# A change to a kernel

A Trainium2 kernel in raw Bass. Each change is traced through the code before it is run; then its result is given, and at the end why.

## The inputs

From the reference program:

~~~python
kernel_name = 'mk_lm_tower_d2_tok_ids256_r4_2b14bd'
~~~

The reference program's inputs, by name, type and shape:

~~~text
x: int32 [16, 1024]
itok_BS_0_255: int32 [16, 1024]
itok_BS_0_511: int32 [16, 1024]
itok_BS_0_127: int32 [16, 1024]
itok_BS_0_63: int32 [16, 1024]
itok_BS_0_3: int32 [16, 1024]
L0_tok_E_et: float32 [64, 16]
L0_tok_E_fc: float32 [64, 16]
L0_tok_E_sc: float32 [128, 16]
L0_tok_E_of: float32 [128, 16]
L0_tok_E_tt: float32 [64, 16]
L0_tok_E_rc: float32 [4, 16]
L0_tok_W: float32 [64, 96]
L0_tok_b: float32 [64]
L0_tok_gamma: float32 [64]
L0_tok_beta: float32 [64]
L0_attn_Wq: float32 [64, 64]
L0_attn_Wkv: float32 [128, 64]
L0_attn_Wproj: float32 [64, 64]
L0_attn_bproj: float32 [64]
L0_ffn_W1: float32 [64, 256]
L0_ffn_b1: float32 [256]
L0_ffn_Wg: float32 [256, 8]
L0_ffn_bg: float32 [8]
L0_ffn_Wd: float32 [8, 256, 64]
L0_ffn_bd: float32 [8, 64]
L1_attn_WQ: float32 [64, 512]
L1_attn_WK: float32 [64, 512]
L1_attn_WV: float32 [64, 512]
L1_attn_Wout: float32 [512, 64]
L1_attn_bout: float32 [64]
L1_ffn_hl_w: float32 [4, 16, 64]
L1_ffn_hl_b: float32 [4, 16]
L1_ffn_wq: float32 [4, 4, 16, 16]
L1_ffn_wk: float32 [4, 16, 16]
L1_ffn_wv: float32 [4, 16, 16]
L1_ffn_gate_w: float32 [4, 4, 64]
L1_ffn_gate_b: float32 [4, 4]
L1_ffn_ln_g: float32 [16]
L1_ffn_ln_b: float32 [16]
L1_ffn_fc1_w: float32 [16, 16]
L1_ffn_fc1_b: float32 [16]
L1_ffn_fc2_w: float32 [16, 16]
L1_ffn_fc2_b: float32 [16]
L1_ffn_fnorm_g: float32 [16]
L1_ffn_fnorm_b: float32 [16]
L1_ffn_fgate_w: float32 [4, 64]
~~~

## The kernel

This version passes the check below. Parts that the changes do not touch are left out, as marked.

~~~python
from contextlib import ExitStack
import numpy as np
import concourse.bass as bass
from concourse import mybir
F32 = mybir.dt.float32
BF16 = mybir.dt.bfloat16
FP16 = mybir.dt.float16
I32 = mybir.dt.int32
ACT = mybir.ActivationFunctionType
ALU = mybir.AluOpType
X = mybir.AxisListType.X
XY = mybir.AxisListType.XY
ds = bass.ds
P = 128
S = 1024
T = S // P
HALF = 512
# ... lines 18 to 21 left out
NH, NE, D = 4, 4, 16
# ... lines 23 to 30 left out
def load_weights(k, nc, a):
# ... lines 32 to 64 left out
    k.gq = sb("gq", [C + 1, NH, NE, SLOTS, D], F32)
    k.gk = sb("gk", [C + 1, NH, SLOTS, D], F32)
    k.gsv = sb("gsv", [C + 1, 2 * C], F32)
    k.gatew = sb("gatew", [P, NH, NE, NE * D], F32)
    k.gateb = sb("gateb", [P, NH, NE], F32)
# ... lines 70 to 75 left out
    k.part = sb("part", [P, 4], F32)
# ... lines 77 to 142 left out
    for n in range(NH):
        at = slice(n * D, n * D + D)
# ... lines 145 to 164 left out
def constants(k, nc):
    c = k.sem("const")
    with nc.Block() as block:
        @block.gpsimd
        def _(pool):
            n = 0
            def link(ins):
                nonlocal n
                n += 1
                ins.then_inc(c, 1)
                pool.wait_ge(c, n)
# ... lines 176 to 179 left out
            link(pool.affine_select(out=k.ident[:], in_=k.ident[:], pattern=[[-1, P]], compare_op=ALU.not_equal,
# ... lines 181 to 204 left out
            ):
                link(pool.affine_select(out=view, in_=view, pattern=pattern, compare_op=ALU.not_equal,
# ... lines 207 to 214 left out
            link(pool.memset(k.part[:], 0.0))
            link(pool.memset(k.part[64:128, 0:1], 1.0))
            link(pool.memset(k.part[96:128, 1:2], 1.0))
            for x, v in ((16, 1.0), (32, 0.0), (48, 1.0), (64, 0.0), (80, 1.0), (96, 0.0)):
                cut(k.part[:, 2:3], x, v)
            for x, v in ((48, 1.0), (64, 0.0)):
                cut(k.part[:, 3:4], x, v)
            link(pool.memset(k.gq[:], 0.0))
            link(pool.memset(k.gk[:], 0.0))
PREPARE = (
    ["abs_sum", "abs_all", "scale", "scale_eps", "inverse", "ratio", "above", "below", "sign", "ternary",
# ... lines 226 to 228 left out
    + ["part1", "rest1", "part2", "rest2", "part3"]
# ... lines 230 to 237 left out
def prepare(k, nc):
# ... lines 239 to 244 left out
    with nc.Block() as block:
# ... lines 246 to 293 left out
        def _(dve):
# ... lines 295 to 309 left out
            ts("scale", col[:, 1:2], ps[0][0:C, 0:1], 1.0 / (C * VR), None, ALU.mult)
# ... lines 311 to 327 left out
            copy("part2", k.tab3[:, :, 1], k.tabr[:])
# ... lines 329 to 370 left out
            for n in range(NH):
                q = ps[0][0:C + 1, 0:C].rearrange("p (e o) -> p e o", e=NE)
                for x, s0, s1 in (("a", 0, 2), ("b", 3, 6), ("c", 7, 8)):
                    copy(f"gq_{x}{n}", k.gq[:, n, :, s0:s1], q.unsqueeze(2).to_broadcast([C + 1, NE, s1 - s0, D]))
# ... lines 375 to 413 left out
def root(act, st, eps, size, var_ready, std_ready, turn):
    act.wait_ge(var_ready, turn + 1)
    act.activation(st[:, 2], st[:, 1], ACT.Sqrt, bias=eps, scale=1.0 / size).then_inc(std_ready, 1)
def layer0(k, nc, a):
    NB = k.NB
    ps = k.bank
    with ExitStack() as ctx:
# ... lines 421 to 485 left out
        with nc.Block() as block:
            @block.sync
            def _(sp):
                with sp.Fori(0, NB) as b:
                    sp.wait_ge(s.done, b + 1)
                    for j, name in enumerate(k.id_names):
# ... lines 492 to 499 left out
            def _(act):
                with act.Fori(0, NB) as b:
# ... lines 502 to 504 left out
                    for j in range(2):
                        act.activation(xT[:, j * HALF:(j + 1) * HALF], ps[j][0:C, :], ACT.Copy).then_inc(s.xT_ready, 1)
# ... lines 507 to 512 left out
                    for j in range(2):
                        act.activation(xT[:, j * HALF:(j + 1) * HALF], ps[j][0:C, :], ACT.Copy).then_inc(s.xT_f, 1)
# ... lines 515 to 523 left out
                    for j in range(2):
                        act.activation(k.xa[:, ds(b * S + j * HALF, HALF)], ps[j][:], ACT.Copy).then_inc(s.hi_done, 1)
# ... lines 526 to 686 left out
A_TASKS = (
# ... lines 688 to 694 left out
    (("row", 0),),
# ... lines 696 to 699 left out
NEXT = ("q", "k", "v", "max", "row")
NPB = 4
def attention1(k, nc):
# ... lines 703 to 705 left out
    with ExitStack() as ctx:
# ... lines 707 to 727 left out
        s.taken = k.sem("a1_taken")
# ... lines 729 to 734 left out
        TAKEN = {t: j for j, t in enumerate(A_LIST)}
        def listed(slot):
            j = sum(len(x) for x in A_TASKS[:slot])
            return [(j + i, *t) for i, t in enumerate(A_TASKS[slot])]
# ... lines 739 to 749 left out
        with nc.Block() as block:
# ... lines 751 to 762 left out
            def _(act):
                def split_q(par, n, j, c):
                    act.wait_ge(s.task, A_N * n + j + 1)
                    cols = slice(c * HALF, (c + 1) * HALF)
                    act.activation(qa[:, par, cols], ps[A_BANKS[j % 3]], ACT.Copy).then_inc(s.split, 1)
                    act.activation(qb[0:C, par, cols], ps[A_BANKS[j % 3]][0:C], ACT.Copy).then_inc(s.split, 1)
                def split_k(par, n, j, c):
                    act.wait_ge(s.task, A_N * n + j + 1)
                    act.activation(ka[:, par, c * HALF:(c + 1) * HALF], ps[A_BANKS[j % 3]], ACT.Copy)\
# ... lines 772 to 778 left out
                def head(par, g, first, last):
                    for kt in range(T):
# ... lines 781 to 787 left out
                        act.activation(prob[:, kt % NPB], k.psum[:, 2 * (kt % 2):2 * (kt % 2) + 2].rearrange("p b n -> p (b n)"),
                                       ACT.Exp, scale=k.escale[:]).then_inc(s.exp, 1)
# ... lines 790 to 797 left out
                def copy_out(par, g):
                    act.wait_ge(s.pv, T * (g + 1))
                    act.activation(un[:, par], ps[6], ACT.Copy).then_inc(s.copied, 1)
# ... lines 801 to 803 left out
            def _(pe):
                def task(par, n, j, kind, c, skip=False):
                    bank = ps[A_BANKS[j % 3]]
                    if skip:
                        if not (isinstance(n, int) and A_N * n + j == 0):
# ... lines 809 to 811 left out
                    if not (isinstance(n, int) and n == 0 and j < 3):
                        pe.wait_ge(s.taken, A_N * n + j - 2)
# ... lines 814 to 828 left out
                    elif kind == "max":
                        if c == 0:
                            pe.wait_ge(s.taken, A_N * n + TAKEN["k", 1] + 1)
                        last = pe.matmul(bank, lhsT=qa[:, par, (c // 2) * P:(c // 2 + 1) * P],
                                         rhs=ka[:, par, (c % 2) * HALF:(c % 2 + 1) * HALF], start=True, stop=True)
                    elif kind == "row":
# ... lines 835 to 851 left out
                def score(par, g, kt, first):
                    if kt == 0:
                        pe.wait_ge(s.taken, A_N * (g + 1))
                    if kt >= 2 or not first:
                        pe.wait_ge(s.exp, T * g + kt - 1)
                    keys = slice(kt * P, (kt + 1) * P)
                    for half in range(2):
                        bank = ps[2 * (kt % 2) + half]
                        cols = slice(half * HALF, (half + 1) * HALF)
# ... lines 861 to 863 left out
                def values(par, g, kt):
                    pe.wait_ge(s.exp, T * g + kt + 1)
                    if kt == 0 and not (isinstance(g, int) and g == 0):
                        pe.wait_ge(s.copied, g)
                    for half in range(2):
                        last = pe.matmul(ps[6][half * C:(half + 1) * C], lhsT=v[:, par, kt],
                                         rhs=prob[:, kt % NPB, half * HALF:(half + 1) * HALF],
                                         start=(kt == 0), stop=(kt == T - 1), skip_group_check=True)
                    last.then_inc(s.pv, 1)
                def head(par, g, first, last):
                    for kt in range(T):
# ... lines 875 to 878 left out
                        if kt:
                            values(par, g, kt - 1)
                        elif not first:
                            values(1 - par, g - 1, T - 1)
# ... lines 883 to 886 left out
                values(1, heads - 1, T - 1)
                for j, kind in ((0, "den"), (1, "out")):
                    task(1, heads + 1, j, kind, 0)
            @block.vector
            def _(dve):
                def task(par, n, j, kind, c, link, skip=False):
                    bank = ps[A_BANKS[j % 3]]
                    if skip:
                        if not (isinstance(n, int) and A_N * n + j == 0):
                            dve.wait_ge(s.taken, A_N * n + j)
                        dve.sem_inc(s.taken, 1)
                        return
                    dve.wait_ge(s.task, A_N * n + j + 1)
                    cols = slice(c * HALF, (c + 1) * HALF)
                    if kind == "q":
                        dve.wait_ge(s.split, 6 * n + 2 * c + 2)
                        dve.tensor_tensor(qa[C:P, par, cols], bank[C:P], qa[C:P, par, cols], ALU.subtract)\
                           .then_inc(s.taken, 1)
                    elif kind == "k":
                        dve.wait_ge(s.split, 6 * n + 5 + c)
                        dve.tensor_tensor(kb[0:C, par, cols], bank[0:C], ka[0:C, par, cols], ALU.subtract)\
                           .then_inc(s.taken, 1)
                    elif kind == "v":
                        dve.tensor_copy(v[:, par].rearrange("p t c -> p (t c)"), bank).then_inc(s.taken, 1)
                    elif kind == "max":
                        dve.tensor_reduce(mp[:, c // 2, c % 2:c % 2 + 1], bank, X, ALU.max).then_inc(s.taken, 1)
                        if c == 2 * T - 1:
                            dve.wait_ge(s.taken, A_N * n + j + 1)
                            link(dve.tensor_reduce(mx[:, 0], mp[:], X, ALU.max))
                            link(dve.tensor_scalar(mx[:, 0], mx[:, 0], -1.0 / MSPAN, None, ALU.mult))
                            link(dve.tensor_copy(mm[:, :, 0], mx[:, 0]))
                            link(dve.tensor_tensor(mm[:, :, 1], mx[:, 0], mm[:, :, 0], ALU.subtract))
                            dve.sem_inc(s.maxima, 1)
                    elif kind == "row":
                        dve.tensor_copy(qb[C:C + 2, par], bank[C:C + 2].bitcast(FP16)).then_inc(s.taken, 1)
                    elif kind == "den":
                        link(dve.reciprocal(inv[:], bank[:, 0:T]))
                        link(dve.tensor_scalar(inv[:], inv[:], k.vscale[:], None, ALU.mult))
                        dve.sem_inc(s.taken, 1)
                    elif kind == "out":
                        b = (n - 2) // HEADS
                        link(dve.tensor_tensor(u[:].rearrange("p (a t) c -> p t a c", a=2),
                                               bank.rearrange("p (t a c) -> p t a c", t=4, a=2),
                                               inv[:].rearrange("p (a t) -> p t a", a=2).unsqueeze(3)
                                               .to_broadcast([P, 4, 2, C]), ALU.mult))
                        dve.sem_inc(s.taken, 1)
                        at = k.h[:, ds(b * T, T), :]
                        link(dve.tensor_tensor(at, at, u[:], ALU.add))
                def tasks(par, n, skipped, steps):
                    for slot in range(T):
                        for j, kind, c in listed(slot):
                            task(par, n, j, kind, c, steps, skip=kind in skipped)
                def prologue():
                    link = Chain(dve, s.d, 0, D_STEPS)
                    tasks(0, 0, ("den", "out"), link)
                    link.fill(dve)
                def head(par, g, first, last):
                    link = Chain(dve, s.d, g + 1, D_STEPS)
                    skipped = (NEXT if last else ()) + (("den", "out") if first else ())
                    tasks(1 - par, g + 1, skipped, link)
                    link.fill(dve)
                for t in (kb,):
                    dve.memset(t[C:C + 2], MSPAN).then_inc(s.start, 1)
                pairs(dve, head, prologue)
                link = Chain(dve, s.d, heads + 1, D_STEPS)
                for j, kind in ((0, "den"), (1, "out")):
                    task(1, heads + 1, j, kind, 0, link)
F_UNITS = [(half, kt, pair) for half in range(2) for kt in range(4 * half + 4) for pair in range(2)]
F_PIECES = (
    ((0, 0, 128, 0), (2, 0, 384, 128)),
    ((1, 0, 256, 0), (5, 512, 256, 256)),
    ((3, 0, 512, 0),),
    ((4, 0, 512, 0),),
    ((4, 512, 128, 0), (6, 512, 384, 128)),
    ((5, 0, 512, 0),),
    ((6, 0, 512, 0),),
    ((7, 0, 512, 0),),
    ((7, 512, 512, 0),),
)
NV = len(F_PIECES)
def f_slots(sequence):
# ... lines 968 to 982 stand in the diff
    return slots
BANKLESS = ("gate", "mix", "sum")
NEXT_F = ("turn", "sv", "k", "q", "max", "row")
def f_numbered(sequence):
    j, out = 0, []
    for slot in f_slots(sequence):
        row = []
        for kind, c in slot:
            row.append((None if kind in BANKLESS else j, kind, c))
            j += kind not in BANKLESS
        out.append(row)
    return out, j
def feedforward1(k, nc):
    NB = k.NB
    ps = k.bank
    lists = [f_numbered(m == NH - 1) for m in range(NH)]
    sizes = [n for _, n in lists]
    TB, L3 = sum(sizes), sizes[3]
    assert TB % len(A_BANKS) == 0
    PIECES = 2 + 2 * NE
    number = [{(kind, c): j for slot in sl for j, kind, c in slot} for sl, _ in lists]
    units = len(F_UNITS)
    groups = units // 2
    with ExitStack() as ctx:
        def sb(name, shape, dt):
            return ctx.enter_context(nc.sbuf_tensor(name, shape, dt))
        hb = sb("f_hb", [P, T, C], F32)
        hT = sb("f_hT", [C + 1, S], F32)
        sv = sb("f_sv", [P, T, 2 * C], F32)
        vh = sb("f_vh", [P, 2, T, 32], F32)
        nz = sb("f_nz", [P, NH, T, D], F32)
        qf = sb("f_qf", [P, 2, NE, S], BF16)
        kf = sb("f_kf", [P, 2, S], BF16)
        p1 = sb("f_p1", [P, 2, HALF], BF16)
        r1 = sb("f_r1", [P, 2, HALF], F32)
        p2 = sb("f_p2", [P, 2, HALF], BF16)
        prob = sb("f_prob", [P, NPB, 2, HALF], F32)
        oc = sb("f_oc", [P, 2, HALF], F32)
        rs = sb("f_rs", [P, 2, 4 * NE], F32)
        o = sb("f_o", [P, 2, 4, NE, D], F32)
        prod = sb("f_prod", [P, 2, 4, NE, NE * D], F32)
        lg = sb("f_lg", [P, 4, NE], F32)
        eg = sb("f_eg", [P, 4, NE], F32)
        gs = sb("f_gs", [P, 2, 4, NE], F32)
        gm = sb("f_gm", [P, 3, 4], F32)
        mp = sb("f_mp", [P, 4, 2], F32)
        mx = sb("f_mx", [P, T], F32)
        mm = sb("f_mm", [P, 2, T, 2], BF16)
        s = Parts()
        s.start = k.sem("f_start")
        s.tokens = k.sem("f_tokens")
        s.task = k.sem("f_task")
        s.taken = k.sem("f_taken")
        s.part1 = k.sem("f_part1")
        s.part2 = k.sem("f_part2")
        s.laid = k.sem("f_laid")
        s.scores = k.sem("f_scores")
        s.exp = k.sem("f_exp")
        s.pv = k.sem("f_pv")
        s.copied = k.sem("f_copied")
        s.maxima = k.sem("f_maxima")
        s.o_ready = k.sem("f_o_ready")
        s.prod_ready = k.sem("f_prod_ready")
        s.lg_ready = k.sem("f_lg_ready")
        s.eg_ready = k.sem("f_eg_ready")
        s.gs_ready = k.sem("f_gs_ready")
        s.mix_ready = k.sem("f_mix_ready")
        s.d = k.sem("f_d")
        D_STEPS = 44
        def base(m, b):
            return TB * b + L3 + sum(sizes[:m])
        def heads(eng, run_list, head):
            run_list(3, 0, -1, False, False)
            def sequence(b, first, last):
                for m in range(NH):
                    head(m, b, first and m == 0, last and m == NH - 1)
            sequence(0, True, False)
            if NB > 2:
                with eng.Fori(1, NB - 1) as b:
                    sequence(b, False, False)
            sequence(NB - 1, False, True)
        def left_out(kind, c, g, first, last):
            if kind in NEXT_F:
                return last
            if isinstance(g, int) and g < 0:
                return True
            return first and c == 1
        with nc.Block() as block:
            @block.gpsimd
            def _(pool):
                def piece(par, g, n):
                    count = PIECES * (g + 1) + n + 1
                    pool.wait_ge(s.part2, count)
                    dst = kf[:, 1 - par, (n % 2) * HALF:(n % 2 + 1) * HALF] if n < 2 else \
                        qf[:, 1 - par, (n - 2) // 2, (n % 2) * HALF:(n % 2 + 1) * HALF]
                    pool.tensor_tensor(dst, r1[:, n % 2], p2[:, n % 2], ALU.subtract).then_inc(s.laid, 1)
                def mixture(m, g, kind, c):
                    mo, go = (m, g) if c == 0 else ((m + 3) % 4, g - 1)
                    if kind == "out":
                        pool.wait_ge(s.o_ready, 2 * go + c + 1)
                        pool.tensor_tensor(
                            prod[:, c], o[:, c].rearrange("p t e d -> p t (e d)").unsqueeze(2)
                            .to_broadcast([P, 4, NE, NE * D]),
                            k.gatew[:, mo].unsqueeze(1).to_broadcast([P, 4, NE, NE * D]), ALU.mult)\
                            .then_inc(s.prod_ready, 1)
                    else:
                        pool.wait_ge(s.gs_ready, 2 * go + c + 1)
                        pool.tensor_tensor(
                            prod[:, c, :, 0].rearrange("p t (e d) -> p t e d", e=NE), o[:, c],
                            gs[:, c].unsqueeze(3).to_broadcast([P, 4, NE, D]), ALU.mult)\
                            .then_inc(s.mix_ready, 1)
                def run_list(m, at, g, first, last):
                    par = m % 2
                    for slot in lists[m][0]:
                        for j, kind, c in slot:
                            if left_out(kind, c, g, first, last):
                                continue
                            if kind in ("k", "q"):
                                piece(par, g, c if kind == "k" else 2 + c)
                            if kind in ("out", "mix"):
                                mixture(m, g, kind, c)
                def head(m, b, first, last):
                    run_list(m, base(m, b), b * NH + m, first, last)
                    if m == 1:
                        tokens(b + 1)
                def tokens(b):
                    if isinstance(b, int) and b == NB:
                        return
                    if not (isinstance(b, int) and b == 0):
                        passed(pool, k.seen, s.task, TB * (b - 1) + 2)
                    pool.tensor_copy(hb[:], k.mixed[:, ds(b * T, T)].rearrange("p t n d -> p t (n d)")).then_inc(s.tokens, 1)
                tokens(0)
                heads(pool, run_list, head)
                for kind in ("out", "mix"):
                    mixture(0, NB * NH, kind, 1)
# ... lines 1118 to 1140 stand in the diff
                        act.wait_ge(s.o_ready, 2 * g + half - 1)
                    act.activation(oc[:, half], ps[6], ACT.Copy).then_inc(s.copied, 1)
                def gates(g, half):
                    act.wait_ge(s.lg_ready, 2 * g + half + 1)
                    act.activation(eg[:], lg[:], ACT.Exp).then_inc(s.eg_ready, 1)
                def run_list(m, at, g, first, last):
                    for u in range(units):
                        run_slot(m, u, at, g, first, last)
                def head(m, b, first, last):
                    g = b * NH + m
                    for u, (half, kt, pair) in enumerate(F_UNITS):
                        off = max(0, kt * P - half * HALF)
                        act.wait_ge(s.scores, units * g + u + 1)
                        if u >= NPB or not first:
                            act.wait_ge(s.pv, groups * g + u // 2 - 1)
                        act.activation(prob[:, u % NPB, :, 0:HALF - off],
# ... lines 1157 to 1167 stand in the diff
                at_static = [(L3 + sum(sizes[:m])) % 3 for m in range(NH)]
                heads(act, run_list, head)
                copy_out(NB * NH - 1, 1)
                gates(NB * NH - 1, 1)
            @block.tensor
            def _(pe):
                at_static = [(L3 + sum(sizes[:m])) % 3 for m in range(NH)]
                def task(m, at, j, kind, c, g, skip):
                    bank = ps[A_BANKS[(at_static[m] + j) % 3]]
                    par = 1 - m % 2
                    n = (m + 1) % NH
                    if skip:
                        if not (isinstance(at, int) and at + j == 0):
                            pe.wait_ge(s.task, at + j)
                        pe.sem_inc(s.task, 1)
                        return
                    if kind == "turn" and not (isinstance(at, int) and at + j < 3):
                        passed(pe, k.seen, s.taken, at + j - 2)
                    elif not (isinstance(at, int) and at + j < 3):
                        pe.wait_ge(s.taken, at + j - 2)
                    if kind == "turn":
                        if c == 0:
                            passed(pe, k.seen, s.tokens, (g + 1) // NH + 1)
                        for t in range(4):
                            last = pe.transpose(bank[0:C, t * P:(t + 1) * P], hb[:, 4 * c + t], k.ident[:])
                    elif kind == "sv":
                        if c == 0:
                            pe.wait_ge(s.taken, at + j)
                        for x, t in enumerate(range(3 * c, min(3 * c + 3, T))):
                            last = pe.matmul(bank[:, x * P:(x + 1) * P], lhsT=hT[:, t * P:(t + 1) * P], rhs=k.gsv[:],
                                             start=(x == 0), stop=True, skip_group_check=True)
                    elif kind in ("k", "q"):
                        cols = slice((c % 2) * HALF, (c % 2 + 1) * HALF)
                        w = k.gk[:, n] if kind == "k" else k.gq[:, n, c // 2]
                        last = pe.matmul(bank, lhsT=w.rearrange("i s d -> i (s d)"), rhs=hT[:, cols], start=True, stop=True)
                    elif kind == "max":
                        e, v = c // NV, c % NV
                        if v == 0:
                            pe.wait_ge(s.laid, PIECES * (g + 1) + 2 + 2 * e + 2)
                        for x, (qt, k0, nk, col) in enumerate(F_PIECES[v]):
                            diagonal = k0 + nk == (qt + 1) * P
                            last = pe.matmul(bank[:, col:col + nk], lhsT=qf[:, par, e, qt * P:(qt + 1) * P],
                                             rhs=kf[:, par, k0:k0 + nk], start=(x == 0), stop=not diagonal,
                                             skip_group_check=True)
                            if diagonal:
                                last = pe.matmul(bank[:, col + nk - P:col + nk], lhsT=k.identb[:], rhs=k.mask_q[:],
                                                 start=False, stop=True, skip_group_check=True)
                    elif kind == "row":
                        pe.wait_ge(s.maxima, NE * (g + 1) + c + 1)
                        for t in range(T):
                            last = pe.transpose(bank[32:34].bitcast(BF16)[:, t * P:(t + 1) * P], mm[:, c % 2, t], k.identb[:])
                    elif kind == "out":
                        gh = g if c == 0 else g - 1
                        pe.wait_ge(s.copied, 2 * gh + c + 1)
                        for t in range(4):
                            last = pe.transpose(bank[:, t * P:(t + 1) * P], oc[:, c, t * P:(t + 1) * P], k.ident[:])
                    last.then_inc(s.task, 1)
                def run_slot(m, u, at, g, first, last, part=slice(None)):
                    for j, kind, c in lists[m][0][u][part]:
                        if j is not None:
                            task(m, at, j, kind, c, g, left_out(kind, c, g, first, last))
                def run_list(m, at, g, first, last):
                    pe.wait_ge(s.start, 4)
                    for u in range(units):
                        run_slot(m, u, at, g, first, last)
                def score(m, g, u, first):
                    half, kt, pair = F_UNITS[u]
                    par = m % 2
                    if u >= 2 or not first:
                        pe.wait_ge(s.exp, units * g + u - 1)
                    off = max(0, kt * P - half * HALF)
                    q0 = half * HALF + off
                    for x in range(2):
                        e = 2 * pair + x
                        bank = ps[2 * (u % 2) + x]
                        diagonal = kt * P >= half * HALF
                        last = pe.matmul(bank[:, 0:HALF - off], lhsT=kf[:, par, kt * P:(kt + 1) * P],
                                         rhs=qf[:, par, e, q0:(half + 1) * HALF], start=True, stop=not diagonal,
                                         skip_group_check=True)
                        if diagonal:
                            last = pe.matmul(bank[:, 0:P], lhsT=k.identb[:], rhs=k.mask_k[:], start=False, stop=True,
                                             skip_group_check=True)
                    last.then_inc(s.scores, 1)
                def values(m, g, grp):
                    half, kt, _ = F_UNITS[2 * grp]
                    par = m % 2
                    off = max(0, kt * P - half * HALF)
                    pe.wait_ge(s.exp, units * g + 2 * grp + 2)
                    if kt == 0 and not (half == 0 and isinstance(g, int) and g == 0):
                        pe.wait_ge(s.copied, 2 * g + half)
                    for e in range(NE):
                        last = pe.matmul(ps[6][32 * e:32 * e + 32, off:HALF], lhsT=vh[:, par, kt],
                                         rhs=prob[:, (2 * grp + e // 2) % NPB, e % 2, 0:HALF - off],
                                         start=(kt == 0), stop=(kt == 4 * half + 3), skip_group_check=True)
                    last.then_inc(s.pv, 1)
                def head(m, b, first, last):
                    g = b * NH + m
                    at = base(m, b)
# ... lines 1266 to 1279 stand in the diff
            @block.vector
            def _(dve):
                at_static = [(L3 + sum(sizes[:m])) % 3 for m in range(NH)]
                def task(m, at, j, kind, c, g, skip, link):
                    par = 1 - m % 2
                    n = (m + 1) % NH
                    if skip:
                        if j is not None:
                            if not (isinstance(at, int) and at + j == 0):
                                dve.wait_ge(s.taken, at + j)
                            dve.sem_inc(s.taken, 1)
                        return
                    if j is not None:
                        bank = ps[A_BANKS[(at_static[m] + j) % 3]]
                        dve.wait_ge(s.task, at + j + 1)
                    mo, go = (m, g) if c == 0 else ((m + 3) % 4, g - 1)
                    if kind == "turn":
                        dve.tensor_copy(hT[0:C, c * HALF:(c + 1) * HALF], bank[0:C]).then_inc(s.taken, 1)
                    elif kind == "sv":
                        t0, t1 = 3 * c, min(3 * c + 3, T)
                        dve.tensor_copy(sv[:, t0:t1], bank[:, 0:(t1 - t0) * P].rearrange("p (t x) -> p t x", x=P))\
                           .then_inc(s.taken, 1)
                    elif kind in ("k", "q"):
                        x = c if kind == "k" else 2 + c
# ... lines 1304 to 1311 stand in the diff
                        dve.tensor_tensor(r1[:, x % 2], bank, p1[:, x % 2], ALU.subtract).then_inc(s.taken, 1)
                    elif kind == "max":
                        e, v = c // NV, c % NV
                        pieces = F_PIECES[v]
                        for x, (qt, k0, nk, col) in enumerate(pieces):
                            to = mx[:, qt:qt + 1] if qt < 4 else mp[:, qt - 4, k0 // HALF:k0 // HALF + 1]
                            ins = dve.tensor_reduce(to, bank[:, col:col + nk], X, ALU.max)
                            if x == len(pieces) - 1:
                                ins.then_inc(s.taken, 1)
                            else:
                                link.mark(ins)
                        if v == NV - 1:
                            dve.wait_ge(s.taken, at + j + 1)
                            link.settle()
                            link(dve.tensor_reduce(mx[:, 4:8], mp[:], X, ALU.max))
                            link(dve.tensor_scalar(mm[:, e % 2, :, 0], mx[:], -1.0, None, ALU.mult))
                            link(dve.scalar_tensor_tensor(mm[:, e % 2, :, 1], mx[:], -1.0, mm[:, e % 2, :, 0],
                                                          ALU.mult, ALU.subtract))
                            dve.sem_inc(s.maxima, 1)
                    elif kind == "row":
                        dve.tensor_copy(qf[32:34, par, c], bank[32:34].bitcast(BF16)).then_inc(s.taken, 1)
                    elif kind == "out":
                        all_ = bank.rearrange("p (g x) -> p g x", x=32)
                        link(dve.reciprocal(rs[:, c], all_[:, :, D]))
                        o_c = o[:, c].rearrange("p t e d -> p (t e) d")
                        link(dve.tensor_tensor(o_c, all_[:, :, 0:D], wide(rs[:, c], D), ALU.mult))
                        link(dve.tensor_tensor(
                            o[:, c], o[:, c], nz[:, mo, 4 * c:4 * c + 4].unsqueeze(2).to_broadcast([P, 4, NE, D]), ALU.mult))
                        dve.sem_inc(s.o_ready, 1)
                        dve.sem_inc(s.taken, 1)
                    elif kind == "gate":
                        dve.wait_ge(s.prod_ready, 2 * go + c + 1)
                        link(dve.tensor_reduce(lg[:], prod[:, c], X, ALU.add))
                        link(dve.tensor_tensor(lg[:], lg[:], rows(k.gateb[:, mo], 4), ALU.add))
                        link(dve.tensor_reduce(gm[:, 0], lg[:], X, ALU.max))
                        dve.tensor_tensor(lg[:], lg[:], wide(gm[:, 0], NE), ALU.subtract).then_inc(s.lg_ready, 1)
                    elif kind == "mix":
                        dve.wait_ge(s.eg_ready, 2 * go + c + 1)
                        link(dve.tensor_reduce(gm[:, 1], eg[:], X, ALU.add))
                        link(dve.reciprocal(gm[:, 2], gm[:, 1]))
                        dve.tensor_tensor(gs[:, c], eg[:], wide(gm[:, 2], NE), ALU.mult).then_inc(s.gs_ready, 1)
                    elif kind == "sum":
                        dve.wait_ge(s.mix_ready, 2 * go + c + 1)
                        bo = go // NH
                        link(dve.tensor_reduce(k.mixed[:, ds(bo * T + 4 * c, 4), mo],
                                               prod[:, c, :, 0].rearrange("p t (e d) -> p t d e", e=NE), X, ALU.add))
                def run_list(m, at, g, first, last):
                    link = Chain(dve, s.d, g + 1, D_STEPS)
                    for u in range(units):
                        for j, kind, c in lists[m][0][u]:
                            task(m, at, j, kind, c, g, left_out(kind, c, g, first, last), link)
                    assert link.n <= D_STEPS, link.n
                    link.fill(dve)
                def head(m, b, first, last):
                    run_list(m, base(m, b), b * NH + m, first, last)
                dve.memset(hT[C:C + 1], 1.0).then_inc(s.start, 1)
                dve.memset(vh[:], 0.0).then_inc(s.start, 1)
                dve.wait_ge(s.start, 2)
                dve.memset(vh[:, :, :, D:D + 1], 1.0).then_inc(s.start, 2)
                heads(dve, run_list, head)
                link = Chain(dve, s.d, NB * NH + 1, D_STEPS)
                for j, kind in ((0, "out"), (None, "gate"), (None, "mix"), (None, "sum")):
                    task(0, base(0, NB), j, kind, 1, NB * NH, False, link)
def normalize1(k, nc):
    k.mixed = k.xa[:].bitcast(F32).rearrange("p (t n d) -> p t n d", n=NH, d=D)
    with ExitStack() as ctx:
        def sb(name, shape, dt):
            return ctx.enter_context(nc.sbuf_tensor(name, shape, dt))
        xc = sb("n_xc", [P, 2, T, C], F32)
        sq = sb("n_sq", [P, 2, T, C], F32)
        st = sb("n_st", [P, 2, 4, T], F32)
        d = k.sem("n_d")
        var, std = ([k.sem(f"n_{w}{j}") for j in range(2)] for w in ("var", "std"))
        with nc.Block() as block:
            @block.scalar
            def _(act):
                with act.Fori(0, k.NB // 2) as b:
                    for j in range(2):
                        root(act, st[:, j], k.eps_ln[:], C, var[j], std[j], b)
            @block.vector
# ... lines 1392 to 1429 left out
def finish1(k, nc, out):
# ... lines 1431 to 1433 left out
    with ExitStack() as ctx:
# ... lines 1435 to 1470 left out
        with nc.Block() as block:
            @block.scalar
            def _(act):
                with act.Fori(0, NB) as b:
                    root(act, st, k.eps_ffn[:], D, var[0], std[0], b)
                    for j in range(2):
                        cols = slice(j * HALF, (j + 1) * HALF)
# ... lines 1478 to 1481 left out
                    act.activation(fT[:], k.psum[0:C, 0:2].rearrange("p a n -> p (a n)"), ACT.Copy).then_inc(s.oT_ready, 1)
# ... lines 1483 to 1515 left out
            def _(dve):
                with dve.Fori(0, NB) as b:
# ... lines 1518 to 1529 left out
                    link(dve.tensor_scalar(nzT[:], fT[:], 0.0, None, ALU.not_equal))
# ... lines 1531 to 1619 left out
~~~

## The check

Each version is built for the chip and then run in the instruction-level simulator with its race detector on. The run must end, and the outputs must be finite and agree with the reference within bounds. A version can fail by a data race, a semaphore race, a deadlock, NaN or inf, wrong values, a read of memory that it has not written, or a refusal by the build. The simulator fills memory that was never written with NaN and refuses most reads of bytes that still belong to an earlier tile.

## Change 1, to the kernel above

~~~diff
--- before.py
+++ after.py
@@ -968,15 +968,18 @@
     slots = [[] for _ in F_UNITS]
     if sequence:
         slots[0] += [("turn", 0), ("turn", 1), ("sv", 0), ("sv", 1), ("sv", 2)]
-    slots[0] += [("k", 0), ("k", 1)]
-    slots[2] += [("out", 1)]
+    slots[0] += [("k", 0)]
+    slots[1] += [("k", 1)]
+    slots[4] += [("out", 1)]
+    slots[12] += [("out", 0)]
     for e in range(NE):
-        slots[1 + 5 * e - (e > 0)] += [("q", 2 * e), ("q", 2 * e + 1)]
+        first = (2, 5, 9, 13)[e]
+        slots[first] += [("q", 2 * e)]
+        slots[first + 1] += [("q", 2 * e + 1)]
         for v in range(NV):
-            slots[3 + 5 * e + v * 5 // NV].append(("max", e * NV + v))
-        slots[min(9 + 5 * e, 23)].append(("row", e))
-    slots[11].append(("out", 0))
-    for at, half in ((5, 1), (14, 0)):
+            slots[5 + (e * NV + v) * 17 // (NE * NV)].append(("max", e * NV + v))
+        slots[(11, 15, 19, 23)[e]].append(("row", e))
+    for at, half in ((7, 1), (15, 0)):
         slots[at].append(("gate", half))
         slots[at + 2].append(("mix", half))
         slots[at + 4].append(("sum", half))
@@ -1118,23 +1121,21 @@
             @block.scalar
             def _(act):
                 def run_slot(m, u, at, g, first, last):
-                    par = m % 2
-                    pieces = [(j, c if kind == "k" else 2 + c) for j, kind, c in lists[m][0][u]
-                              if kind in ("k", "q") and not left_out(kind, c, g, first, last)]
-                    for x, (j, n) in enumerate(pieces):
-                        count = PIECES * (g + 1) + n + 1
+                    def pieces(u):
+                        return [(j, c if kind == "k" else 2 + c) for j, kind, c in lists[m][0][u]
+                                if kind in ("k", "q") and not left_out(kind, c, g, first, last)]
+                    for j, n in pieces(u - 1) if u else ():
+                        side = 2 if n < 2 else 0
+                        act.wait_ge(s.taken, at + j + 1)
+                        if not (isinstance(g, int) and g < 0 and n < 2):
+                            act.wait_ge(s.laid, PIECES * (g + 1) + n - 1)
+                        act.activation(p2[:, n % 2], r1[:, n % 2], ACT.Copy, scale=k.part[:, side + 1:side + 2])\
+                           .then_inc(s.part2, 1)
+                    for j, n in pieces(u):
                         side = 2 if n < 2 else 0
                         act.wait_ge(s.task, at + j + 1)
                         act.activation(p1[:, n % 2], ps[A_BANKS[(at_static[m] + j) % 3]], ACT.Copy,
                                        scale=k.part[:, side:side + 1]).then_inc(s.part1, 1)
-                    for x, (j, n) in enumerate(pieces):
-                        count = PIECES * (g + 1) + n + 1
-                        side = 2 if n < 2 else 0
-                        act.wait_ge(s.taken, at + j + 1)
-                        if not (isinstance(g, int) and g < 0 and n < 2):
-                            act.wait_ge(s.laid, count - 2)
-                        act.activation(p2[:, n % 2], r1[:, n % 2], ACT.Copy, scale=k.part[:, side + 1:side + 2])\
-                           .then_inc(s.part2, 1)
                 def copy_out(g, half):
                     act.wait_ge(s.pv, groups * g + (4 if half == 0 else groups))
                     if not (isinstance(g, int) and g == 0):
@@ -1157,11 +1158,11 @@
                                        k.psum[:, 2 * (u % 2):2 * (u % 2) + 2, 0:HALF - off], ACT.Exp,
                                        scale=float(np.sqrt(D))).then_inc(s.exp, 1)
                         run_slot(m, u, base(m, b), g, first, last)
-                        if u == 0 and not first:
+                        if u == 2 and not first:
                             copy_out(g - 1, 1)
-                        if u == 8:
+                        if u == 10:
                             copy_out(g, 0)
-                        if u == 7 and not first:
+                        if u == 8 and not first:
                             gates(g - 1, 1)
                         if u == 16:
                             gates(g, 0)
@@ -1266,14 +1267,12 @@
                     pe.wait_ge(s.taken, at)
                     for u in range(units):
                         score(m, g, u, first)
-                        if u == 0 and not first:
+                        run_slot(m, u, at, g, first, last, slice(0, 1))
+                        if u == 1 and not first:
                             values(1 - m % 2, g - 1, groups - 1)
-                        if u % 2 == 0 and u:
-                            run_slot(m, u, at, g, first, last, slice(0, 1))
-                            values(m, g, u // 2 - 1)
-                            run_slot(m, u, at, g, first, last, slice(1, None))
-                        else:
-                            run_slot(m, u, at, g, first, last)
+                        if u % 2 == 1 and u > 1:
+                            values(m, g, (u - 3) // 2)
+                        run_slot(m, u, at, g, first, last, slice(1, None))
                 heads(pe, run_list, head)
                 values(1, NB * NH - 1, groups - 1)
                 task(0, base(0, NB), 0, "out", 1, NB * NH, False)
@@ -1304,8 +1303,9 @@
                         if kind == "k" and c == 0:
                             if n == 0:
                                 dve.wait_ge(s.taken, at + j)
+                            link(dve.tensor_scalar(nz[:, n], sv[:, :, n * D:(n + 1) * D], 0.0, None, ALU.not_equal))
+                        if kind == "q" and c == 0:
                             link(dve.tensor_copy(vh[:, par, :, 0:D], sv[:, :, C + n * D:C + (n + 1) * D]))
-                            link(dve.tensor_scalar(nz[:, n], sv[:, :, n * D:(n + 1) * D], 0.0, None, ALU.not_equal))
                         dve.wait_ge(s.part1, PIECES * (g + 1) + x + 1)
                         if not (isinstance(g, int) and g < 0 and x < 2):
                             dve.wait_ge(s.laid, PIECES * (g + 1) + x - 1)
~~~

### Trace

1. The hunks in order.
 - `f_slots`: moves k, q, out, max, row, gate, mix and sum among the 24 slots.
 - ACT `run_slot`: writes `p2` one slot after `p1`. Touches `p1`, `p2`, `r1`, `part1`, `part2`, `taken`, `laid`.
 - ACT `head`: `copy_out(g-1,1)` goes to u=2, `copy_out(g,0)` to u=10, `gates(g-1,1)` to u=8.
 - PE `head`: the last group of the previous head goes to u=1, `values(m,g,(u-3)//2)` to odd u. Touches `ps[6]`, `prob`, `vh`, `pv`.
 - DVE: the `vh` copy moves from k 0 to q 0; `nz` stays at k 0.

2. The slot table. F_UNITS has 8+16=24 units. Slot 0 holds (turn, sv when m=3) and k0; slot 1 k1; 2 q0; 3 q1; 4 out1. Max index i=9e+v lands in 5+17i//36: 0–2 in slot 5, 3–4 in 6, 5–6 in 7, 7–8 in 8, 9–10 in 9, 17–19 in 13, 26–27 in 17, 34–35 in 21. In append order slot 5 is [max0, max1, max2, q2], slot 6 [max3, max4, q3], slot 9 [max9, max10, q4, mix1], slot 10 [max11, max12, q5], slot 11 [row0, max13, max14, sum1], slot 12 [out0, max15, max16], slot 13 [max17, max18, max19, q6], slot 14 [max20, max21, q7]. Rows sit in 11, 15, 19, 23; gate/mix/sum in 7/9/11 and 15/17/19. No index exceeds 23. Banked jobs number 52, or 57 for m=3, so TB=213=3·71 and the assertion holds. Numbering stays in slot order for every engine.

3. Does any q reach its maxima late? Max0 waits `s.laid` at 10(g+1)+4, which is q1 laid; ACT issues its `p2` in slot 4. PE is at slot 5, so score(4) is already out and exp(4) can run. Max9 (slot 9) needs q3, whose `p2` is in ACT slot 7. Max18 (slot 13) needs q5, ACT slot 11. Max27 (slot 17) needs q7, ACT slot 15. Each supplier lies in an earlier slot.

4. ACT staging buffers. For piece n, `p1[:, n % 2]` is overwritten without a wait on its reader, DVE's subtract of n-2. The `p2` step of n-2 executed `act.wait_ge(s.taken, at + j + 1)` for that job. Pieces occupy slots 0,1,2,3,5,6,9,10,13,14, and `p2` of slot u-1 precedes `p1` of slot u. For q0 in slot 2, k0's `p2` ran in slot 1. For q7 in slot 14, q5's ran in slot 11. Across heads, q6's and q7's ran in slots 14 and 15. This closes on the `taken` wait.

5. `p2[:, n % 2]` was read by Pool piece n-2; the wait `PIECES*(g+1)+n-1` is exactly that piece's count, and equals the former `count - 2`. `r1[:, n % 2]` is rewritten by DVE for n+2 only after `laid` shows piece n finished; Pool itself waited `part2`, so ACT's read of `r1` is done too. In the prologue (g=-1) n=2 waits laid ≥1, supplied by k0, whose `p2` comes in ACT slot 1 before `p1` of k1. No piece is in slot 23, so no deferred `p2` is dropped.

6. `vh[:, par]` with par=1-m%2 is the buffer that `values(1 - m % 2, g - 1, groups - 1)` reads. Can the copy overtake it? PE at u=1 issues score(1), then slot 1's k1 through `slice(0, 1)`, then those values. The q0 task follows at u=2. DVE's q0 starts with `dve.wait_ge(s.task, at + j + 1)`, and the Trainium skill's TensorE page states that matmuls start and complete in program order. The old position k0 would now be too early, but the copy has moved to q0. Its source `sv` is ordered by the k0 wait when n=0, and the next readers of `vh` wait `pe.wait_ge(s.taken, at)`. `nz[:, n]` with n=(m+1)%4 differs from the rows read by out1 ((m+3)%4) and out0 (m).

7. Values and `prob`. Odd u gives group 0 at u=3, 3 at 9, 4 at 11, 10 at 23, and 11 at the next u=1, or in the tail. ACT's exp(u) needs pv ≥12g+u//2-1. For u=0 and 1 of a later head that is 12g-1: group 10, issued at u=23. For u=2 and 3 it is 12g: issued at PE u=1, before score(2). For u=4 it is 12g+1: group 0, issued at u=3. For u=12 it is 12g+5: group 4, at u=11. Each is issued before the score that the same exp awaits. Group (u-3)//2 itself needs exp only up to u-2, the same exp that score(u) needed. No cycle.

8. `ps[6]`. `copy_out(g-1,1)` at ACT u=2 waits pv 12g, met from PE u=1. Group 0 at u=3 waits copied ≥2g, which is that copy. Before the copy ACT runs `p2` of k1 and `p1` of q0; q0's task comes from PE u=2, so neither needs u=3. `copy_out(g,0)` at u=10 waits pv 12g+4, group 3 from u=9; group 4 at u=11 waits copied 2g+1. ACT slot 10 first needs q4 taken and q5's task, both from PE slots 9 and 10. No write meets the read, and no wait circles back.

9. Output half 1. PE out1 in slot 4 waits copied 2g, given at ACT u=2. Pool's out1 comes after its q1 piece, supplied by ACT slot 4, and before q2. DVE gate1 in slot 7 waits prod_ready 2g. ACT gates at u=8 wait lg_ready 2g, supplied by DVE slot 7. Mix1 in DVE slot 9 waits eg_ready 2g. DVE q4 earlier in that slot needs ACT's slot 9 `p1`, which follows the gates and does not await mix1. Pool does q4, then mix1, then q5; DVE sum1 in slot 11 needs only mix1.

10. Output half 0. Out0 in slot 12 waits copied 2g+1 from u=10. Pool runs q5, out0, q6, q7, so q6 waits on DVE out0 at slot 12, already before q6 in slot 13. Gate0 in slot 15, ACT gates at 16, mix0 in 17, sum0 in 19. Does the shared `lg`/`eg` collide? Mix1 (slot 9) precedes gate0 (15), and mix0 (17) precedes the next gate1 (7). `prod[:, c]` and `o[:, c]` are reused for the next head only after the matching sum waited `mix_ready`. Counts stay 2g for half 1, then 2g+1 for half 0.

11. `mm[:, e % 2]`. Max26 writes parity 0 in slot 17, after row0 (11); max35 writes parity 1 in slot 21, after row1 (15). Next head's max8 follows row2 (19), max17 follows row3 (23). Row writes of `qf[32:34]` follow PE maxima that waited `laid`, so Pool's full-height pieces are already in place.

12. First and last. For first, only c=1 items go; the PE task is skipped with its increment. For last, turn, sv, k, q, max and row are skipped, with both PE and DVE waiting for the previous count before `sem_inc`. Out1 in slot 4 keeps its number. The tail issues group 11, job 0 and half-1 copies as before, which matches out1 being left over. Chain steps per list are unchanged: two links merely sit in different pieces. The body of `Chain` is left out, so its 44-step bound rests on this equal count.

13. Weighing. No fault was found. The riskiest access is the `vh` copy against the delayed last values group; DVE's wait on q0's task closes it, since PE issues the values at u=1 and q0 at u=2. The next is `ps[6]` reuse, closed by copied ≥2g at u=3. The forecast is that the version passes.

Verdict before the run: it passes the check (chance of passing: 90 in 100).

### Result

The version passed the check.

## Why change 1 passed

A near version failed with a data race:

~~~text
RaceCondition: Single-core race (core 0)
WRITE(f_vh) without proper synchronization with prior op READ(f_vh) which is PE instruction #17573, but this WRITE is only synchronized with PE instructions through #17564.
Prior Instruction I-7307 :  PE Matmult out=[dt.float32@psum_set+396672:[[4096, 32], [1, 128]]] in=[dt.float32@f_prob_set+3584:[[4096, 128], [1, 128]], dt.float32@f_vh_set+224:[[512, 128], [1, 32]]] start_tensor_calc=False stop_tensor_calc=True tile_size=(128, 32) tile_position=(0, 96)  update:S[f_pv]++1
[cut]
~~~

From that version to this one:

~~~diff
--- before.py
+++ after.py
@@ -1304,6 +1304,7 @@
                             if n == 0:
                                 dve.wait_ge(s.taken, at + j)
+                            link(dve.tensor_scalar(nz[:, n], sv[:, :, n * D:(n + 1) * D], 0.0, None, ALU.not_equal))
+                        if kind == "q" and c == 0:
                             link(dve.tensor_copy(vh[:, par, :, 0:D], sv[:, :, C + n * D:C + (n + 1) * D]))
-                            link(dve.tensor_scalar(nz[:, n], sv[:, :, n * D:(n + 1) * D], 0.0, None, ALU.not_equal))
                         dve.wait_ge(s.part1, PIECES * (g + 1) + x + 1)
                         if not (isinstance(g, int) and g < 0 and x < 2):
~~~

The tightest place is `vh`. PE now issues the last value group of head g-1 at `if u == 1 and not first:`, after slot 0's k0 and slot 1's k1. That group reads `vh[:, 1 - m % 2]`, the half which DVE refills through `par = 1 - m % 2`. In the kernel before the change the group ran at `if u == 0 and not first:`, ahead of slot 0, so k0's `dve.wait_ge(s.task, at + j + 1)` covered it.

The new guard, `if kind == "q" and c == 0:`, puts the copy behind q0's task. q0 sits in slot 2 and PE issues it after the group. The TensorE page states that matmuls complete in program order, so q0's increment implies that the reads are done.

The near version kept the copy at k0. Its message names a `f_vh` write against a PE matmul at `f_vh_set+224` (parity 0, kt 7) and `f_prob_set+3584` (slot 3, x=1) at `tile_position=(0, 96)`: e=3 of group 11. The write was covered only through #17564, not #17573. The gap of nine fits four matmuls of score(1), k1 and four value matmuls after k0, if waits carry no number. The ordering rule comes from the code and that page, the race from the message.

The trace in hindsight. The forecast was right. Step 6 decided it: it found the delayed group, said that "The old position k0 would now be too early", and closed the copy on q0's task. The near run confirms that remark. Recounting slots, `laid`, `pv` and `copied` counts gave the trace's values. Step 12 rests on the left-out body of `Chain`; the passing run settles that doubt for the simulator, as it does for the deadlock questions in steps 7 to 10. Nothing in the run speaks for the chip.

To carry over. When a consumer's matmul group is moved later on the PE queue, check that each refill of its operand is ordered by a wait behind the increment on that group's last matmul, on a later one or on an explicit drain after it, or by a draining barrier; an increment from a task now ahead of it no longer covers the read.
